# A change to a kernel

A Trainium2 kernel in Tile for eight cores. Each change is traced through the code before it is run; then its result is given, and at the end why.

## The inputs

From the reference program:

~~~python
kernel_name = 'mk_cond_seq_d2_seqx_r2_2882f8'
~~~

The reference program's inputs, by name, type and shape, before any split over the cores:

~~~text
x: bfloat16 [2, 2048, 512]
cond_1024: bfloat16 [2, 512]
L0_cond_w_scale: bfloat16 [512, 512]
L0_cond_w_offset: bfloat16 [512, 512]
L0_cond_wq: bfloat16 [512, 512]
L0_cond_wk: bfloat16 [512, 512]
L0_cond_wv: bfloat16 [512, 512]
L0_cond_wo: bfloat16 [512, 512]
L0_cond_mlp_ln_scale: bfloat16 [512]
L0_cond_w1: bfloat16 [512, 2048]
L0_cond_w2: bfloat16 [2048, 512]
L1_cond_attention_weights: bfloat16 [512, 16]
L1_cond_temperature: bfloat16 [1, 1, 16]
L1_cond_values: bfloat16 [512, 16, 64]
L1_cond_operator: bfloat16 [1024, 512]
L1_cond_ff1: bfloat16 [1024, 512]
L1_cond_ff1_bias: bfloat16 [1, 1, 512]
L1_cond_ff2: bfloat16 [512, 512]
L1_cond_ff2_bias: bfloat16 [1, 1, 512]
L1_cond_ln_gamma: bfloat16 [512]
L1_cond_ln_beta: bfloat16 [512]
~~~

## The kernel

This version passes the check below.

~~~python
import numpy as np
import concourse.bass as bass
from concourse import mybir
dt = mybir.dt
F32, F16, BF16, I32 = dt.float32, dt.float16, dt.bfloat16, dt.int32
AF = mybir.ActivationFunctionType
ALU = mybir.AluOpType
AX = mybir.AxisListType
PSUM = bass.MemoryType.PSUM
GROUPS = [list(range(8))]
ET = mybir.EngineType
DELTA = 70.0
QSCALE = float(1.0 / np.sqrt(512.0))
GELU_C = float(np.sqrt(2.0 / np.pi))
def input_shard_spec():
    b = ("core_a",)
    h = ("core_b", "hbm")
    return {
        "x": (b, None, None),
        "cond_1024": (b, None),
        "L0_cond_wq": (None, h),
        "L0_cond_wk": (None, h),
        "L0_cond_wv": (None, h),
        "L1_cond_operator": (("core_a", "core_b", "hbm"), None),
    }
def _tables():
    f16 = np.float16
    inv = 10000.0 ** (-np.arange(0, 32, 2, dtype=np.float64) / 32)
    pos = (np.arange(4)[:, None, None] * 128 + np.arange(4)[None, :, None] * 512
           + np.arange(128)[None, None, :]).reshape(-1)
    grid = inv[:, None] * pos[None, :].astype(np.float64)
    cos = np.tile(np.repeat(np.cos(grid), 2, axis=0), (4, 1))
    sin = np.tile(np.repeat(np.sin(grid), 2, axis=0), (4, 1))
    cs = np.stack([cos, sin], axis=1).astype(f16)
    ident = np.eye(128, dtype=f16)
    rot = np.zeros((128, 128), f16)
    for i in range(0, 128, 2):
        rot[i + 1, i] = -1.0
        rot[i, i + 1] = 1.0
    tri = np.concatenate([np.triu(np.ones((128, 128))), np.ones((128, 128))], axis=1)
    c16 = np.concatenate([ident, rot, tri], axis=1).astype(f16)
    sel = np.zeros((16, 1024), f16)
    for h in range(16):
        sel[h, 64 * h:64 * h + 64] = 1.0
    percore = np.zeros((8, 128, 20), np.float32)
    for r in range(8):
        percore[r, :, 0:4] = (r % 4) * 512 + 1 + np.arange(4)[None, :] * 128 + np.arange(128)[:, None]
        for s in range(8):
            same = s // 4 == r // 4
            percore[r, :, 4 + s] = 1.0 if same and s < r else 0.0
            percore[r, :, 12 + s] = 0.0 if same else -3.0e38
    pads = np.zeros((2, 32, 4096), f16)
    pads[0, 0] = 1.0
    return cs, c16, sel, percore, pads
class Timeline:
    def __init__(self):
        self.at = {}
    def add(self, base, steps):
        for off, f in steps:
            self.at.setdefault(base + off, []).append(f)
    def run(self, hs):
        for f in self.at.pop(hs, []):
            f()
    def rest(self):
        for hs in sorted(self.at):
            self.run(hs)
def kernel(tc, ins, outs):
    nc = tc.nc
    out = outs[0]
    V, S, G, T, SY = nc.vector, nc.scalar, nc.gpsimd, nc.tensor, nc.sync
    cs_t, c16, sel, percore, pads_t = _tables()
    pads_d = nc.inline_tensor(pads_t, "pads_t")
    cs_d, c16_d = nc.inline_tensor(cs_t, "cs_t"), nc.inline_tensor(c16, "c16_t")
    sel_d, pc_d = nc.inline_tensor(sel, "sel_t"), nc.inline_tensor(percore, "pc_t")
    with (
        tc.sbuf_pool(name="w", bufs=1) as wp,
        tc.sbuf_pool(name="act", bufs=1) as ap,
        tc.sbuf_pool(name="tmp", bufs=2) as tp,
        tc.sbuf_pool(name="pt", bufs=3) as ptp,
        tc.tile_pool(name="ps_s", bufs=2, space=PSUM) as pss,
        tc.tile_pool(name="ps_y", bufs=1, space=PSUM) as psy,
        tc.tile_pool(name="ps_m", bufs=2, space=PSUM) as psm,
    ):
        def mps(dtype=F32):
            return psm.tile([128, 512], dtype, tag="m", name="m_ps")
        order = tc.manual_schedule(engines={ET.PE, ET.Activation, ET.DVE, ET.SP, ET.Pool})
        order.__enter__()
        xr = ins["x"][0].rearrange("(r c p) d -> c p r d", r=4, c=4, p=128)
        xall = ap.tile([128, 4, 4, 512], BF16, name="xall", tag="xt")
        xt = [xall[:, tb] for tb in range(4)]
        SY.dma_start(out=xt[0], in_=xr[0])
        wqkv = wp.tile([128, 4, 384], BF16, name="wqkv", tag="wqkv")
        condT = wp.tile([128, 4], BF16, name="condT")
        wso = wp.tile([128, 8, 512], BF16, name="wso", tag="wso")
        c16s = wp.tile([128, 512], F16, name="c16s")
        css = wp.tile([128, 2, 2048], F16, name="css", tag="cs")
        S.dma_start(out=condT[:], in_=ins["cond_1024"][0].rearrange("(t p) -> p t", p=128))
        S.dma_start(out=c16s[:], in_=c16_d[:])
        SY.dma_start(out=wso[:, 0:4, :], in_=ins["L0_cond_w_scale"].rearrange("(t p) n -> p t n", p=128))
        for i, n in enumerate(("k", "q", "v")):
            S.dma_start(out=wqkv[:, :, 128 * i:128 * i + 128],
                        in_=ins["L0_cond_w" + n].rearrange("(t p) n -> p t n", p=128))
        SY.dma_start(out=wso[:, 4:8, :], in_=ins["L0_cond_w_offset"].rearrange("(t p) n -> p t n", p=128))
        SY.dma_start(out=css[:, :, 0:512], in_=cs_d[:, :, 0:512])
        SY.dma_start(out=xt[1], in_=xr[1])
        for tb in range(2, 4):
            SY.dma_start(out=xt[tb], in_=xr[tb])
        for tb in range(1, 4):
            SY.dma_start(out=css[:, :, 512 * tb:512 * tb + 512], in_=cs_d[:, :, 512 * tb:512 * tb + 512])
        ident, rot, tri = c16s[:, 0:128], c16s[:, 128:256], c16s[:, 256:512]
        def loadw(ap_, shape, name, tag=None, pieces=1):
            t = wp.tile(shape, BF16, name=name, **({"tag": tag} if tag else {}))
            src, n = ap_.rearrange("(t p) n -> p t n", p=128), shape[1] // pieces
            return t, [lambda i=i: G.dma_start(out=t[:, n * i:n * i + n], in_=src[:, n * i:n * i + n])
                       for i in range(pieces)]
        def small_loads():
            d = {}
            steps = []
            for key, src, shape, tag, pieces in (
                    ("wo", ins["L0_cond_wo"], [128, 4, 512], None, 1),
                    ("w1", ins["L0_cond_w1"], [128, 4, 2048], "w1", 4),
                    ("w2", ins["L0_cond_w2"], [128, 16, 512], "w2", 4),
                    ("aw", ins["L1_cond_attention_weights"], [128, 4, 16], None, 1),
                    ("ff2", ins["L1_cond_ff2"], [128, 4, 512], None, 1)):
                d[key], st = loadw(src, shape, key, tag, pieces)
                steps += st
            d["sels"] = wp.tile([16, 1024], F16, name="sels")
            steps.append(lambda: G.dma_start(out=d["sels"][:], in_=sel_d[:]))
            def colvec(ap1, n, name):
                t = wp.tile([128, n], BF16, name=name)
                f = wp.tile([128, n], F32, name=name + "f")
                steps.append(lambda: G.dma_start(out=t[:], in_=ap1.rearrange("(t p) -> p t", p=128)))
                casts.append(lambda: G.tensor_copy(out=f[:], in_=t[:]))
                return f
            casts = []
            d["lnsc"] = colvec(ins["L0_cond_mlp_ln_scale"], 4, "lnsc")
            d["f1b"] = colvec(ins["L1_cond_ff1_bias"][0, 0], 4, "f1b")
            tmpb = wp.tile([128, 16], BF16, name="tmpb")
            steps.append(lambda: G.dma_start(out=tmpb[:], in_=ins["L1_cond_temperature"][0].broadcast_to([128, 16])))
            d["temp"] = tmpb
            rows = wp.tile([128, 3, 512], BF16, name="rows", tag="wqkv")
            def rowvec(ap1, i):
                steps.append(lambda: G.dma_start(
                    out=rows[:, i, :], in_=ap1.rearrange("(o n) -> o n", o=1).broadcast_to([128, 512])))
                return rows[:, i, :]
            d["f2b"] = rowvec(ins["L1_cond_ff2_bias"][0, 0], 0)
            d["gam"] = rowvec(ins["L1_cond_ln_gamma"], 1)
            d["bet"] = rowvec(ins["L1_cond_ln_beta"], 2)
            return d, steps + casts
        def late_loads(d):
            st = []
            def piece(i):
                if i == 0:
                    d["ff1"], a = loadw(ins["L1_cond_ff1"], [128, 8, 512], "ff1", "wso", 2)
                    d["val"], b = loadw(ins["L1_cond_values"].rearrange("d h k -> d (h k)"), [128, 4, 1024], "val",
                                        "cs", 2)
                    st.extend(a + b)
                st[i]()
            return [lambda i=i: piece(i) for i in range(4)]
        def sp_loads(d):
            pid = SY.partition_id()
            d["xo"] = ap.tile([128, 4, 512], BF16, name="xo")
            SY.dma_start(out=d["xo"][:], in_=ins["x"][0, bass.ds((pid % 4) * 512, 512), :]
                         .rearrange("(t p) d -> p t d", p=128))
            d["pcs"] = wp.tile([128, 20], F32, name="pcs")
            SY.dma_start(out=d["pcs"][:], in_=pc_d[bass.ds(pid, 1)].rearrange("a p f -> (a p) f"))
            d["opT"] = wp.tile([128, 4, 128], BF16, name="opT")
            SY.dma_start_transpose(out=d["opT"][:], in_=ins["L1_cond_operator"][:, :])
        gb = (V.partition_id() // 4) * 4
        ones = wp.tile([128, 32], BF16, name="ones")
        V.memset(ones[:], 1.0)
        eps5 = wp.tile([128, 1], F32, name="eps5")
        V.memset(eps5[:], 1e-5)
        eps6 = wp.tile([128, 1], F32, name="eps6")
        V.memset(eps6[:], 1e-6)
        kp = ap.tile([128, 2, 2048], F16, name="kp", tag="kp")
        qpall = ap.tile([128, 4, 2, 512], F16, name="qpall")
        qp = [qpall[:, j] for j in range(4)]
        for i, t in enumerate((kp, qpall)):
            for hh in range(2):
                G.dma_start(out=t[64 * hh + 32:64 * hh + 64].rearrange("p a b -> p (a b)" if i == 0 else "p a b c -> p (a b c)"),
                            in_=pads_d[i])
        ysend = [ap.tile([128, 8, 128], F16, name=f"ysend{j}") for j in range(2)] * 2
        yrecv = [ap.tile([128, 8, 128], F16, name=f"yrecv{j}") for j in range(4)]
        v16 = ap.tile([128, 16, 128], BF16, name="v16")
        def rsqrt_newton(dst, var, n, eps, its=2, V=V):
            v = tp.tile([128, n], F32, name="nw_v")
            i = tp.tile([128, n], I32, name="nw_i")
            a = tp.tile([128, n], F32, name="nw_a")
            nc.vector.tensor_scalar(v[:], var, eps, None, op0=ALU.add)
            nc.vector.tensor_single_scalar(i[:], v[:].bitcast(I32), 1, op=ALU.logical_shift_right)
            nc.vector.tensor_scalar(dst.bitcast(I32), i[:], -1, 1597463007, op0=ALU.mult, op1=ALU.add)
            for _ in range(its):
                V.tensor_tensor(out=a[:], in0=dst, in1=dst, op=ALU.mult)
                V.tensor_tensor(out=a[:], in0=a[:], in1=v[:], op=ALU.mult)
                V.tensor_scalar(a[:], a[:], -0.5, 1.5, op0=ALU.mult, op1=ALU.add)
                V.tensor_tensor(out=dst, in0=dst, in1=a[:], op=ALU.mult)
        D = {}
        xn, xnT = {}, {}
        def ln_dve_stats(tb):
            st = tp.tile([128, 4, 6], F32, name="st")
            mv = tp.tile([128, 4, 2], F32, name="mv")
            rstd = tp.tile([128, 4], F32, name="rstd")
            def stat(t):
                V.bn_stats(out=st[:, t, :], in_=xt[tb][:, t, :])
                V.bn_aggr(out=mv[:, t, :], in_=st[:, t, :])
            def fin():
                rsqrt_newton(rstd[:], mv[:, :, 1], 4, 1e-5)
                xn[tb] = tp.tile([128, 4, 512], F16, name="xn", tag="g4")
            def apply(t):
                V.tensor_scalar(xn[tb][:, t, :], xt[tb][:, t, :], mv[:, t, 0:1], rstd[:, t:t + 1],
                                op0=ALU.subtract, op1=ALU.mult)
            return ([lambda t=t: stat(t) for t in range(4)] + [fin]
                    + [lambda t=t: apply(t) for t in range(4)])
        def ln_early(tb, n_dve):
            st = tp.tile([128, 4, 6], F32, name="st")
            mv = tp.tile([128, 4, 2], F32, name="mv")
            sx = tp.tile([128, 4], F32, name="sx")
            sxx = tp.tile([128, 4], F32, name="sxx")
            m2 = tp.tile([128, 4], F32, name="m2")
            rstd = tp.tile([128, 4], F32, name="rstd")
            nmr = tp.tile([128, 4], F32, name="nmr")
            def stat(t):
                if t < n_dve:
                    V.bn_stats(out=st[:, t, :], in_=xt[tb][:, t, :])
                    V.bn_aggr(out=mv[:, t, :], in_=st[:, t, :])
                    return
                junk = tp.tile([128, 512], BF16, name="junk", tag="h2")
                S.activation(junk[:], xt[tb][:, t, :], AF.Copy, accum_out=sx[:, t:t + 1])
                S.activation(junk[:], xt[tb][:, t, :], AF.Square, accum_out=sxx[:, t:t + 1])
            def fin():
                c = slice(n_dve, 4)
                V.tensor_scalar(mv[:, c, 0], sx[:, c], 1.0 / 512, None, op0=ALU.mult)
                V.tensor_tensor(out=m2[:, c], in0=mv[:, c, 0], in1=mv[:, c, 0], op=ALU.mult)
                V.scalar_tensor_tensor(out=mv[:, c, 1], in0=sxx[:, c], scalar=1.0 / 512, in1=m2[:, c],
                                       op0=ALU.mult, op1=ALU.subtract)
                S.activation(rstd[:], mv[:, :, 1], AF.Sqrt, bias=eps5[:])
                V.reciprocal(out=rstd[:], in_=rstd[:])
                V.scalar_tensor_tensor(out=nmr[:], in0=mv[:, :, 0], scalar=-1.0, in1=rstd[:], op0=ALU.mult, op1=ALU.mult)
                xn[tb] = tp.tile([128, 4, 512], F16, name="xn", tag="g4")
            def apply(t, act):
                if act:
                    S.activation(xn[tb][:, t, :], xt[tb][:, t, :], AF.Identity, scale=rstd[:, t:t + 1],
                                 bias=nmr[:, t:t + 1])
                else:
                    V.tensor_scalar(xn[tb][:, t, :], xt[tb][:, t, :], mv[:, t, 0:1], rstd[:, t:t + 1],
                                    op0=ALU.subtract, op1=ALU.mult)
            return stat, fin, apply
        def xbar(tb):
            xnT[tb] = tp.tile([128, 4, 512], F16, name="xnT")
            for t in range(4):
                SY.dma_start_transpose(out=xnT[tb][:, :, 128 * t:128 * t + 128], in_=xn[tb][:, t, :])
        warm = wp.tile([128, 1], F32, name="warm")
        S.activation(warm[:], eps5[:], AF.Sqrt)
        stat0, fin0, apply0 = ln_early(0, 3)
        stat1, fin1, apply1 = ln_early(1, 0)
        for t in (3, 0, 1, 2):
            stat0(t)
        so_ps = mps()
        so = wp.tile([128, 8], F32, name="so")
        off16 = wp.tile([128, 4, 1], F16, name="off16")
        w16 = wp.tile([128, 4, 384], F16, name="w16")
        ob = wp.tile([128, 2], F32, name="ob")
        obv = wp.tile([128, 128], F32, name="obv")
        def cond_mm(i):
            for m in range(4):
                for k in range(4):
                    T.matmul(so_ps[:, 4 * i + m:4 * i + m + 1], lhsT=wso[:, 4 * i + k, 128 * m:128 * m + 128],
                             rhs=condT[:, k:k + 1], start=(k == 0), stop=(k == 3))
        cond_mm(0)
        fin0()
        for t in range(4):
            apply0(t, t == 3)
        V.tensor_copy(out=so[:, 0:4], in_=so_ps[:, 0:4])
        for k in range(4):
            V.tensor_scalar(w16[:, k, :], wqkv[:, k, :], so[:, k:k + 1], None, op0=ALU.mult)
        xnT[0] = tp.tile([128, 4, 512], F16, name="xnT")
        for d in range(4):
            tps = psy.tile([128, 512], F16, name="t_ps", tag=("z_ps" if d % 2 else "y_ps"))
            for t in range(4):
                T.transpose(tps[:, 128 * t:128 * t + 128], xn[0][:, t, 128 * d:128 * d + 128], ident)
            if d % 2:
                V.tensor_copy(out=xnT[0][:, d, :], in_=tps[:])
            else:
                S.copy(xnT[0][:, d, :], tps[:])
        cond_mm(1)
        V.tensor_copy(out=off16[:, :, 0], in_=so_ps[:, 4:8])
        ob_ps = mps()
        for i in range(2):
            for k in range(4):
                T.matmul(ob_ps[:, 128 + i:129 + i], lhsT=wqkv[:, k, 128 * i:128 * i + 128], rhs=off16[:, k, :],
                         start=(k == 0), stop=(k == 3))
        for k in range(4):
            T.matmul(ob_ps[:, 0:128], lhsT=off16[:, k, :].broadcast_to([128, 128]), rhs=wqkv[:, k, 256:384],
                     start=(k == 0), stop=(k == 3))
        V.tensor_copy(out=ob[:, 0:1], in_=ob_ps[:, 128:129])
        V.tensor_scalar(ob[:, 1:2], ob_ps[:, 129:130], QSCALE, None, op0=ALU.mult)
        V.tensor_copy(out=obv[:], in_=ob_ps[:, 0:128])
        def qkv(tb, early=False):
            blk = slice(512 * tb, 512 * tb + 512)
            raw = {}
            st = []
            def proj(i):
                ps = mps()
                for k in range(4):
                    T.matmul(ps[:], lhsT=w16[:, k, 128 * i:128 * i + 128], rhs=xnT[tb][:, k, :],
                             start=(k == 0), stop=(k == 3))
                raw[i] = tp.tile([128, 512], F16, name="raw", tag="u0")
                if early:
                    S.activation(raw[i][:], ps[:], AF.Identity, scale=QSCALE if i else 1.0, bias=ob[:, i:i + 1])
                else:
                    V.tensor_scalar(raw[i][:], ps[:], QSCALE if i else 1.0, ob[:, i:i + 1], op0=ALU.mult, op1=ALU.add)
            def rope(i):
                ps = mps()
                T.matmul(ps[:], lhsT=rot, rhs=raw[i][:], start=True, stop=True)
                t1 = tp.tile([128, 512], F16, name="t1", tag="u1")
                t2 = tp.tile([128, 512], F16, name="t2", tag="u2")
                (V if early else G).tensor_tensor(out=t1[:], in0=raw[i][:], in1=css[:, 0, blk], op=ALU.mult)
                V.tensor_tensor(out=t2[:], in0=ps[:], in1=css[:, 1, blk], op=ALU.mult)
                raw[i] = tp.tile([128, 512], F16, name="kq", tag="kq")
                V.tensor_tensor(out=raw[i][:], in0=t1[:], in1=t2[:], op=ALU.add)
            def pad(i, h):
                hh, p = h % 2, h // 2
                if i:
                    G.tensor_copy(out=qp[tb][64 * hh:64 * hh + 32, p, :], in_=raw[i][32 * h:32 * h + 32, :])
                else:
                    G.tensor_copy(out=kp[64 * hh:64 * hh + 32, p, blk], in_=raw[i][32 * h:32 * h + 32, :])
            vps = {}
            def vproj(t0):
                if t0 == 0:
                    vps[0] = mps()
                for t in (t0, t0 + 1):
                    for k in range(4):
                        T.matmul(vps[0][:, 128 * t:128 * t + 128], lhsT=xnT[tb][:, k, 128 * t:128 * t + 128],
                                 rhs=w16[:, k, 256:384], start=(k == 0), stop=(k == 3))
            def vout():
                V.tensor_tensor(out=v16[:, 4 * tb:4 * tb + 4, :], in0=vps[0][:].rearrange("p (a b) -> p a b", a=4),
                                in1=obv[:].rearrange("p (o b) -> p o b", o=1).broadcast_to([128, 4, 128]), op=ALU.add)
            def pads(i):
                for h in range(4):
                    if early and h < 3:
                        hh, p = h % 2, h // 2
                        dst = qp[tb][64 * hh:64 * hh + 32, p, :] if i else kp[64 * hh:64 * hh + 32, p, blk]
                        if h == 2 and i:
                            S.copy(dst, raw[i][32 * h:32 * h + 32, :])
                        else:
                            V.tensor_copy(out=dst, in_=raw[i][32 * h:32 * h + 32, :])
                    else:
                        pad(i, h)
            return [(0, lambda: proj(0)), (1, lambda: proj(1)), (2, lambda: rope(0)), (3, lambda: rope(1)),
                    (3, lambda: pads(0)), (4, lambda: vproj(0)), (5, lambda: vproj(2)), (5, vout), (5, lambda: pads(1))
                    ] if not early else [(0, lambda: proj(0)), (0, lambda: proj(1)), (0, lambda: rope(0)),
                                         (0, lambda: pads(0)), (0, lambda: rope(1)), (0, lambda: pads(1)),
                                         (0, lambda: vproj(0)), (0, lambda: vproj(2)), (0, vout)]
        def rowmax(j):
            mx = tp.tile([128, 4, 4], F32, name="mx")
            cn = tp.tile([128, 4, 4], F16, name="cn")
            def one(r, h):
                ps = mps()
                hh, p = h % 2, h // 2
                T.matmul(ps[:], lhsT=qp[j][64 * hh:64 * hh + 64, p, 128 * r:128 * r + 128],
                         rhs=kp[64 * hh:64 * hh + 64, p, 0:512], start=True, stop=True)
                V.reduce_max(mx[:, r, h:h + 1], ps[:], axis=AX.X)
            def fin():
                if j == 0:
                    cz = tp.tile([128, 4, 4, 32], F16, name="cz", tag="x1")
                    G.memset(cz[:], 0.0)
                    V.tensor_scalar(cz[:, :, :, 0], mx[:], -1.0, -DELTA, op0=ALU.mult, op1=ALU.add)
                    ps = mps()
                    for r in range(4):
                        T.matmul(ps[:, 128 * r:128 * r + 128], lhsT=cz[:, r].rearrange("p a b -> p (a b)"), rhs=ident,
                                 start=True, stop=True)
                    for h in range(4):
                        hh, p = h % 2, h // 2
                        (S.copy if p else V.tensor_copy)(qp[0][64 * hh + 32:64 * hh + 33, p, :], ps[32 * h:32 * h + 1, :])
                    return
                V.tensor_scalar(cn[:], mx[:], -1.0, -DELTA, op0=ALU.mult, op1=ALU.add)
                ps = mps()
                for r in range(4):
                    T.matmul(ps[0:4, 128 * r:128 * r + 128], lhsT=cn[:, r, :], rhs=ident, start=True, stop=True)
                crow = tp.tile([4, 512], F16, name="crow", tag="h2T")
                V.tensor_copy(out=crow[:], in_=ps[0:4, :])
                for h in range(4):
                    hh, p = h % 2, h // 2
                    SY.dma_start(out=qp[j][64 * hh + 32:64 * hh + 33, p, :], in_=crow[h:h + 1, :])
            return [lambda r=r, h=h: one(r, h) for h in range(4) for r in range(4)] + [fin]
        for _, f in qkv(0, early=True):
            f()
        for t in range(4):
            stat1(t)
        rm = rowmax(0)
        for f in rm[:8]:
            f()
        fin1()
        for t in range(4):
            apply1(t, True)
        xbar(1)
        for f in rm[8:]:
            f()
        S.activation(warm[:], eps5[:], AF.Exp)
        pts, ysum = {}, {}
        def scores(j, kt, p):
            if p == 0:
                pts[j, kt] = ptp.tile([128, 4, 512], BF16, name="pt")
            ps = pss.tile([128, 1024], F32, tag="s", name="s_ps")
            for hh in range(2):
                T.matmul(ps[:, 512 * hh:512 * hh + 512], lhsT=kp[64 * hh:64 * hh + 64, p, 128 * kt:128 * kt + 128],
                         rhs=qp[j][64 * hh:64 * hh + 64, p, :], start=True, stop=True)
            S.activation(pts[j, kt][:, 2 * p:2 * p + 2, :].rearrange("p a b -> p (a b)"), ps[:], AF.Exp)
        def pv(j, kt, which):
            if kt == 0 and which == 0:
                ysum[j] = (psy.tile([128, 512], F32, name="y_ps"), psy.tile([128, 512], F32, name="z_ps"))
            acc = ysum[j][which]
            for h in range(4):
                T.matmul(acc[32 * h:32 * h + 32, :], lhsT=(ones[:] if which else v16[:, kt, 32 * h:32 * h + 32]),
                         rhs=pts[j, kt][:, h, :], start=(kt == 0), stop=(kt == 15), tile_position=(0, 32 * h))
        st_ = {}
        def norm(j, last=False):
            y_ps, z_ps = ysum[j]
            rs = tp.tile([128, 512], F32, name="rs", tag="rs")
            ys = tp.tile([128, 512], F32, name="ys", tag="rs")
            def take():
                V.tensor_copy(out=rs[:], in_=z_ps[:])
                V.tensor_copy(out=ys[:], in_=y_ps[:])
            def piece(r):
                c = slice(128 * r, 128 * r + 128)
                V.reciprocal(out=rs[:, c], in_=rs[:, c])
            def scale(src):
                V.tensor_tensor(out=ysend[j][:, bass.ds(gb, 4), :], in0=src[:].rearrange("p (a b) -> p a b", a=4),
                                in1=rs[:].rearrange("p (a b) -> p a b", a=4), op=ALU.mult)
            if last:
                V.reciprocal(out=rs[:], in_=z_ps[:])
                scale(y_ps)
                send(j)
                return []
            take()
            return [(r, lambda r=r: piece(r)) for r in range(4)] + [(4, lambda: scale(ys)), (4, lambda: send(j))]
        def send(j):
            inc = cc.remote_dma_broadcast_einops(yrecv[j][:], ysend[j][:], remote_sem=cc.sems[j],
                                                 rearrange="R p S f -> S p R f")
            cc.wait_inc(cc.sems[j], inc, acquire=[yrecv[j][:]])
        x2b = ap.tile([128, 4, 512], BF16, name="x2b")
        x2T = ap.tile([128, 4, 512], BF16, name="x2T")
        att = ap.tile([128, 4, 16], F32, name="att")
        amax = ap.tile([16, 4], F32, name="amax")
        stat = ap.tile([128, 20], F32, name="stat")
        x2f = ap.tile([128, 4, 512], F16, name="x2f")
        def mlp(j, last):
            L = {}
            def s_wo():
                yT = tp.tile([128, 4, 128], F16, name="yT", tag="yT")
                V.tensor_copy(out=yT[:], in_=yrecv[j][:, bass.ds(gb, 4), :])
                ps = mps()
                for g in range(4):
                    T.matmul(ps[:], lhsT=yT[:, g, :], rhs=D["wo"][:, g, :], start=(g == 0), stop=(g == 3))
                L["x1"] = tp.tile([128, 512], F32, name="x1", tag="x1")
                V.tensor_tensor(out=L["x1"][:], in0=ps[:], in1=D["xo"][:, j, :], op=ALU.add)
            def s_ln():
                x1 = L["x1"]
                st2 = tp.tile([128, 6], F32, name="st2")
                mv2 = tp.tile([128, 2], F32, name="mv2")
                V.bn_stats(out=st2[:], in_=x1[:])
                V.bn_aggr(out=mv2[:], in_=st2[:])
                rstd2 = tp.tile([128, 1], F32, name="rstd2")
                if last:
                    S.activation(rstd2[:], mv2[:, 1:2], AF.Sqrt, bias=eps5[:])
                    V.reciprocal(out=rstd2[:], in_=rstd2[:])
                else:
                    rsqrt_newton(rstd2[:], mv2[:, 1:2], 1, 1e-5, V=G)
                L["mv"], L["rstd"] = mv2, rstd2
            def s_h2():
                x1, mv2, rstd2 = L["x1"], L["mv"], L["rstd"]
                L["x1f"] = tp.tile([128, 512], F32, name="x1f", tag="x1f")
                G.tensor_tensor(out=L["x1f"][:], in0=x1[:], in1=D["f2b"], op=ALU.add)
                L["h2"] = tp.tile([128, 512], F16, name="h2", tag="h2")
                V.tensor_scalar(L["h2"][:], x1[:], mv2[:, 0:1], rstd2[:], op0=ALU.subtract, op1=ALU.mult)
            def s_tr():
                tps = mps(F16)
                for d in range(4):
                    T.transpose(tps[:, 128 * d:128 * d + 128], L["h2"][:, 128 * d:128 * d + 128], ident)
                L["h2T"] = tp.tile([128, 4, 128], F16, name="h2T", tag="h2T")
                for d in range(4):
                    V.tensor_scalar(L["h2T"][:, d, :], tps[:, 128 * d:128 * d + 128], D["lnsc"][:, d:d + 1], None,
                                    op0=ALU.mult)
                L["gT"] = tp.tile([128, 16, 128], BF16, name="gT", tag="g4")
                if not last:
                    L["ub"] = tp.tile([128, 2048], F16, name="ub", tag="xnT")
            def s_w1(f4, half):
                if half == 0:
                    L["u"] = mps()
                ps = L["u"]
                for f in (2 * half, 2 * half + 1):
                    for d in range(4):
                        T.matmul(ps[:, 128 * f:128 * f + 128],
                                 lhsT=D["w1"][:, d, 128 * (4 * f4 + f):128 * (4 * f4 + f) + 128],
                                 rhs=L["h2T"][:, d, :], start=(d == 0), stop=(d == 3))
                if half == 0:
                    return
                dst = L["gT"][:, 4 * f4:4 * f4 + 4, :].rearrange("p a b -> p (a b)")
                if last:
                    S.activation(dst, ps[:], AF.Gelu_apprx_tanh)
                    return
                V.tensor_copy(out=L["ub"][:, 512 * f4:512 * f4 + 512], in_=ps[:])
            def s_gelu():
                S.activation(L["gT"][:].rearrange("p a b -> p (a b)"), L["ub"][:], AF.Gelu_apprx_tanh)
            def s_w2(f4):
                if f4 == 0:
                    L["o"] = mps()
                for f in range(4 * f4, 4 * f4 + 4):
                    T.matmul(L["o"][:], lhsT=L["gT"][:, f, :], rhs=D["w2"][:, f, :], start=(f == 0), stop=(f == 15))
            def s_x2():
                V.tensor_tensor(out=x2b[:, j, :], in0=L["o"][:], in1=L["x1"][:], op=ALU.add)
            def s_x2f():
                V.tensor_tensor(out=x2f[:, j, :], in0=L["o"][:], in1=L["x1f"][:], op=ALU.add)
            def s_x2t():
                tps = mps(BF16)
                for d in range(4):
                    T.transpose(tps[:, 128 * d:128 * d + 128], x2b[:, j, 128 * d:128 * d + 128], identb[:])
                V.tensor_copy(out=x2T[:, :, 128 * j:128 * j + 128], in_=tps[:].rearrange("p (a b) -> p a b", a=4))
            def s_cum():
                ps = mps()
                for d in range(4):
                    o = ps[:, 128 * d:128 * d + 128]
                    for i in range(j + 1):
                        T.matmul(o, lhsT=x2b[:, i, 128 * d:128 * d + 128],
                                 rhs=tri[:, 0:128] if i == j else tri[:, 128:256], start=(i == 0), stop=(i == j))
                L["cx"] = tp.tile([128, 4, 128], BF16, name="cx", tag="yT")
                cxf = L["cx"][:].rearrange("p a b -> p (a b)")
                (S.copy if last else V.tensor_copy)(cxf, ps[:])
                if last:
                    V.tensor_copy(out=stat[:, 0:4], in_=ps[:].rearrange("p (a b) -> p a b", a=4)[:, :, 127])
            def s_val(m0):
                ps = mps()
                for m in range(4):
                    for d in range(4):
                        T.matmul(ps[:, 128 * m:128 * m + 128],
                                 lhsT=D["val"][:, d, 128 * (m0 + m):128 * (m0 + m) + 128],
                                 rhs=L["cx"][:, d, :], start=(d == 0), stop=(d == 3))
                dst = cum[m0 // 4][:, :, 128 * j:128 * j + 128]
                src = ps[:].rearrange("p (a b) -> p a b", a=4)
                if last and m0:
                    S.copy(dst, src)
                else:
                    V.tensor_copy(out=dst, in_=src)
            def s_att():
                ps = mps()
                for d in range(4):
                    T.matmul(ps[0:16, 0:128], lhsT=D["aw"][:, d, :], rhs=x2T[:, d, 128 * j:128 * j + 128],
                             start=(d == 0), stop=(d == 3))
                for d in range(4):
                    T.matmul(ps[:, 128:144], lhsT=x2T[:, d, 128 * j:128 * j + 128], rhs=D["aw"][:, d, :],
                             start=(d == 0), stop=(d == 3))
                V.reduce_max(amax[:, j:j + 1], ps[0:16, 0:128], axis=AX.X)
                V.tensor_copy(out=att[:, j, :], in_=ps[:, 128:144])
            def s_stat():
                am = tp.tile([16, 1], F32, name="am")
                V.reduce_max(am[:], amax[:], axis=AX.X)
                am2 = tp.tile([16, 16], F32, name="am2")
                V.tensor_scalar(am2[:], ident[0:16, 0:16], am[:], None, op0=ALU.mult)
                ps = mps()
                T.matmul(ps[:, 0:16], lhsT=ones32[0:16, :], rhs=am2[:], start=True, stop=True)
                V.tensor_copy(out=stat[:, 4:20], in_=ps[:, 0:16])
                inc = cc.remote_dma_broadcast_einops(stats[:], stat[:], remote_sem=cc.sems[4], repeat="R p f -> S p R f")
                cc.wait_inc(cc.sems[4], inc, acquire=[stats[:]])
            def s_w1f(f4):
                s_w1(f4, 0)
                s_w1(f4, 1)
            if last:
                steps = [s_wo, s_ln, s_h2, s_tr] + [lambda f4=f4: s_w1f(f4) for f4 in range(4)]
                steps += [lambda: S.activation(warm[:], eps5[:], AF.Exp)]
                steps += [lambda f4=f4: s_w2(f4) for f4 in range(4)]
                return steps + [s_x2, s_x2t, s_cum, s_att, s_stat, s_x2f, lambda: s_val(0), lambda: s_val(4)]
            if j == 2:
                off = (0, 1, 4, 5, 7, 8, 9, 10, 12, 14, 15, 16, 17, 18, 18, 19, 19, 20, 21, 21)
            else:
                off = (0, 1, 5, 6, 8, 10, 12, 14, 16, 18, 20, 22, 24, 26, 26, 27, 28, 29, 30, 31)
            steps = [s_wo, s_ln, s_h2, s_tr] + [lambda f4=f4: s_w1f(f4) for f4 in range(4)] + [s_gelu]
            steps += [lambda f4=f4: s_w2(f4) for f4 in range(4)]
            steps += [s_x2, s_x2f, s_x2t, s_cum, lambda: s_val(0), lambda: s_val(4), s_att]
            return list(zip(off, steps))
        identb = wp.tile([128, 128], BF16, name="identb")
        G.tensor_copy(out=identb[:], in_=ident)
        cumt = ap.tile([128, 8, 512], F32, name="cumt", tag="xt")
        cum = [cumt[:, 0:4], cumt[:, 4:8]]
        for j in range(2):
            G.memset(ysend[j][:], 0.0)
        stats = ap.tile([128, 8, 20], F32, name="stats")
        ones32 = wp.tile([16, 128], F32, name="ones32")
        V.memset(ones32[:], 1.0)
        wof = ap.tile([128, 8, 512], BF16, name="wof")
        wofm = tp.tile([128, 512], BF16, name="wofm", tag="u0")
        f1c = wp.tile([128, 4], F32, name="f1c")
        def fuse_w(part):
            ps = mps()
            if part == 0:
                for k in range(4):
                    T.matmul(ps[:], lhsT=D["opT"][:, k, :], rhs=D["ff1"][:, 4 + k, :], start=(k == 0), stop=(k == 3))
                V.tensor_copy(out=wofm[:], in_=ps[:])
            else:
                for m in range(4):
                    for k in range(4):
                        T.matmul(ps[:, m:m + 1], lhsT=D["ff1"][:, 4 + k, 128 * m:128 * m + 128],
                                 rhs=condT[:, k:k + 1], start=(k == 0), stop=(k == 3))
                V.tensor_tensor(out=f1c[:], in0=ps[:, 0:4], in1=D["f1b"][:], op=ALU.add)
        line = Timeline()
        line.add(0, qkv(1))
        l2, l3 = ln_dve_stats(2), ln_dve_stats(3)
        line.add(0, [(i // 2, f) for i, f in enumerate(l2)] + [(4, lambda: xbar(2))])
        line.add(5, [(i // 2, f) for i, f in enumerate(l3)] + [(4, lambda: xbar(3))])
        line.add(8, qkv(2))
        line.add(15, qkv(3))
        line.add(10, [(i, f) for i, f in enumerate(rowmax(1))])
        def open_coll():
            st_["coll"] = tc.collective(replica_groups=GROUPS, sems=6,
                                        shared_outs=[y[:] for y in yrecv] + [stats[:], wof[:]])
            return st_["coll"].__enter__()
        def fuse_send():
            fuse_w(0)
            inc = cc.remote_dma_broadcast_einops(wof[:], wofm[:], remote_sem=cc.sems[5], repeat="R p f -> S p R f")
            cc.wait_inc(cc.sems[5], inc, acquire=[wof[:]])
            fuse_w(1)
        line.add(10, [(0, lambda: sp_loads(D))])
        dl, steps = small_loads()
        D.update(dl)
        line.add(4, list(enumerate(steps)))
        line.add(25, list(enumerate(late_loads(D))))
        for hs in range(128):
            j, kt, p = hs // 32, (hs % 32) // 2, hs % 2
            if hs == 30:
                cc = open_coll()
            if hs == 44:
                fuse_send()
            scores(j, kt, p)
            if hs >= 3 and p == 1:
                n = (hs - 3) // 2
                pv(n // 16, n % 16, 0)
                pv(n // 16, n % 16, 1)
            if hs >= 32 and hs % 32 == 1:
                line.add(hs + 1, norm(j - 1))
                line.add(hs + (11 if j < 3 else 9), mlp(j - 1, False))
                if j < 3:
                    line.add(hs + 2, [(i + i // 2, f) for i, f in enumerate(rowmax(j + 1))])
            line.run(hs)
        for which in range(2):
            pv(3, 15, which)
        norm(3, True)
        line.rest()
        for f in mlp(3, True):
            f()
        st_["coll"].__exit__(None, None, None)
        fps = [pss.tile([128, 1024], F32, tag="s", name="f_ps") for _ in range(2)]
        fm = [fps[m // 2][:, 512 * (m % 2):512 * (m % 2) + 512] for m in range(4)]
        for m in range(4):
            for k in range(4):
                T.matmul(fm[m], lhsT=D["ff1"][:, k, 128 * m:128 * m + 128], rhs=x2T[:, k, :], start=(k == 0), stop=False)
        pcs = D["pcs"]
        gm8 = tp.tile([128, 8, 16], F32, name="gm8")
        V.tensor_tensor(out=gm8[:], in0=stats[:, :, 4:20],
                        in1=pcs[:, 12:20].rearrange("p (r o) -> p r o", o=1).broadcast_to([128, 8, 16]), op=ALU.add)
        gm = tp.tile([128, 16], F32, name="gm")
        V.reduce_max(gm[:], gm8[:].rearrange("p r h -> p h r"), axis=AX.X)
        def rowb(t2d):
            return t2d.rearrange("p (o h) -> p o h", o=1).broadcast_to([128, 4, 16])
        e = tp.tile([128, 4, 16], F32, name="e")
        V.tensor_tensor(out=e[:], in0=att[:], in1=rowb(gm[:]), op=ALU.subtract)
        V.tensor_tensor(out=e[:], in0=e[:], in1=rowb(D["temp"][:]), op=ALU.mult)
        S.activation(e[:], e[:], AF.Exp)
        pm = tp.tile([128, 4, 8], F32, name="pm")
        V.tensor_tensor(out=pm[:], in0=stats[:, :, 0:4].rearrange("p r d -> p d r"),
                        in1=pcs[:, 4:12].rearrange("p (o r) -> p o r", o=1).broadcast_to([128, 4, 8]), op=ALU.mult)
        pref = tp.tile([128, 4], F32, name="pref")
        V.reduce_sum(pref[:], pm[:], axis=AX.X)
        pp = tp.tile([128, 4, 2], BF16, name="pp")
        V.tensor_copy(out=pp[:, :, 0], in_=pref[:])
        V.tensor_tensor(out=pp[:, :, 1], in0=pref[:], in1=pp[:, :, 0], op=ALU.subtract)
        pv_ps = mps()
        for m in range(8):
            for d in range(4):
                T.matmul(pv_ps[:, 2 * m:2 * m + 2], lhsT=D["val"][:, d, 128 * m:128 * m + 128], rhs=pp[:, d, :],
                         start=(d == 0), stop=(d == 3))
        den = tp.tile([128, 4, 16], F32, name="den")
        V.tensor_tensor(out=den[:], in0=e[:], in1=pcs[:, 0:4].rearrange("p (t o) -> p t o", o=1).broadcast_to([128, 4, 16]),
                        op=ALU.mult)
        V.tensor_scalar(den[:], den[:], 1e-30, None, op0=ALU.add)
        V.reciprocal(out=den[:], in_=den[:])
        rat = tp.tile([128, 4, 16], BF16, name="rat")
        V.tensor_tensor(out=rat[:], in0=e[:], in1=den[:], op=ALU.mult)
        rt_ps = mps(BF16)
        for t in range(4):
            T.transpose(rt_ps[0:16, 128 * t:128 * t + 128], rat[:, t, :], identb[:])
        ratT = tp.tile([16, 512], BF16, name="ratT", tag="u0")
        V.tensor_copy(out=ratT[:], in_=rt_ps[0:16, :])
        pcol = tp.tile([128, 8], F32, name="pcol")
        V.reduce_sum(pcol[:], pv_ps[:, 0:16].rearrange("p (m o) -> p m o", o=2), axis=AX.X)
        ao = wp.tile([128, 8, 512], BF16, name="ao", tag="cs")
        rps = {}
        def ratio_b(m):
            rps[m] = mps()
            T.matmul(rps[m][:], lhsT=D["sels"][:, 128 * m:128 * m + 128], rhs=ratT[:], start=True, stop=True)
            V.scalar_tensor_tensor(out=ao[:, m, :], in0=cum[m // 4][:, m % 4, :], scalar=pcol[:, m:m + 1], in1=rps[m][:],
                                   op0=ALU.add, op1=ALU.mult)
        ratio_b(0)
        ratio_b(1)
        for k in range(8):
            if k < 6:
                ratio_b(k + 2)
            for m in range(4):
                T.matmul(fm[m], lhsT=wof[:, k, 128 * m:128 * m + 128], rhs=ao[:, k, :], start=False, stop=(k == 7))
        rT = ap.tile([128, 4, 512], BF16, name="rT", tag="kp")
        for m in range(4):
            if m % 2:
                V.tensor_scalar(rT[:, m, :], fm[m], f1c[:, m:m + 1], 0.0, op0=ALU.add, op1=ALU.max)
            else:
                S.activation(rT[:, m, :], fm[m], AF.Relu, bias=f1c[:, m:m + 1])
        ov = out.rearrange("b (r t p) d -> p (b r) t d", r=4, t=4, p=128)
        fall2 = [wp.tile([128, 2, 8, 512], BF16, name=f"fall{i}", tag=f"w{i + 1}") for i in range(2)]
        falls = [fall2[t // 2][:, t % 2] for t in range(4)]
        with tc.collective(replica_groups=GROUPS, sems=4, shared_outs=[f[:] for f in fall2]) as c2:
            Z = {}
            def stage_a(t):
                ps = (psy.tile([128, 512], F32, name="o_ps", tag=("y_ps" if t % 2 else "z_ps")) if t < 2 else mps())
                for k in range(4):
                    T.matmul(ps[:], lhsT=rT[:, k, 128 * t:128 * t + 128], rhs=D["ff2"][:, k, :], start=(k == 0), stop=False)
                T.matmul(ps[:], lhsT=ident, rhs=x2f[:, t, :], start=False, stop=True)
                st3 = tp.tile([128, 6], F32, name="st3")
                mv3 = tp.tile([128, 2], F32, name="mv3")
                rstd3 = tp.tile([128, 1], F32, name="rstd3")
                V.bn_stats(out=st3[:], in_=ps[:])
                V.bn_aggr(out=mv3[:], in_=st3[:])
                S.activation(rstd3[:], mv3[:, 1:2], AF.Sqrt, bias=eps6[:])
                Z[t] = ps, mv3, rstd3
            def stage_b(t):
                ps, mv3, rstd3 = Z[t]
                nmr3 = tp.tile([128, 1], F32, name="nmr3")
                V.reciprocal(out=rstd3[:], in_=rstd3[:])
                V.scalar_tensor_tensor(out=nmr3[:], in0=mv3[:, 0:1], scalar=-1.0, in1=rstd3[:], op0=ALU.mult, op1=ALU.mult)
                xh = tp.tile([128, 512], F16, name="xh", tag="u2")
                S.activation(xh[:], ps[:], AF.Identity, scale=rstd3[:], bias=nmr3[:])
                Z[t] = xh
            def stage_c(t):
                xh = Z[t]
                V.tensor_tensor(out=xh[:], in0=xh[:], in1=D["gam"], op=ALU.mult)
                fin = tp.tile([128, 512], BF16, name="fin", tag="u1")
                V.tensor_tensor(out=fin[:], in0=xh[:], in1=D["bet"], op=ALU.add)
                inc = c2.remote_dma_broadcast_einops(falls[t], fin[:], remote_sem=c2.sems[t], repeat="R p f -> S p R f")
                c2.wait_inc(c2.sems[t], inc, acquire=[falls[t]])
            S.activation(warm[:], eps5[:], AF.Sqrt)
            stage_a(0)
            stage_a(1)
            stage_b(0)
            stage_a(2)
            stage_b(1)
            stage_c(0)
            stage_a(3)
            stage_b(2)
            stage_c(1)
            stage_b(3)
            stage_c(2)
            stage_c(3)
            for t in range(4):
                SY.dma_start(out=ov[:, 0:4, t, :], in_=falls[t][:, 0:4, :])
                S.dma_start(out=ov[:, 4:8, t, :], in_=falls[t][:, 4:8, :])
        order.__exit__(None, None, None)
~~~

## The check

Each version is built for the chip and then run in the instruction-level simulator with its race detector on. The run must end, and the outputs must be finite and agree with the reference within bounds. A version can fail by a data race, a semaphore race, a deadlock, NaN or inf, wrong values, a read of memory that it has not written, or a refusal by the build. The simulator fills memory that was never written with NaN and refuses most reads of bytes that still belong to an earlier tile. Tile gives a tile its slot at its first write; tiles of one tag take their slots in the order in which the code first writes them, while other ready work may be reordered; a deadlock over slots is found when the kernel is built.

## Change 1, to the kernel above

~~~diff
--- before.py
+++ after.py
@@ -10,6 +10,7 @@
 GROUPS = [list(range(8))]
 ET = mybir.EngineType
 DELTA = 70.0
+SUM_LIMIT = 1e32
 QSCALE = float(1.0 / np.sqrt(512.0))
 GELU_C = float(np.sqrt(2.0 / np.pi))
 def input_shard_spec():
@@ -415,13 +416,70 @@
                 T.matmul(acc[32 * h:32 * h + 32, :], lhsT=(ones[:] if which else v16[:, kt, 32 * h:32 * h + 32]),
                          rhs=pts[j, kt][:, h, :], start=(kt == 0), stop=(kt == 15), tile_position=(0, 32 * h))
         st_ = {}
+        def true_max_block(j):
+            mxa = tp.tile([128, 4, 4, 2], F32, name="mxa")
+            mxt = tp.tile([128, 4, 4], F32, name="mxt")
+            cz = tp.tile([128, 4, 4, 32], F16, name="czf", tag="x1")
+            for h in range(4):
+                hh, p = h % 2, h // 2
+                V.memset(qp[j][64 * hh + 32:64 * hh + 33, p, :], 0.0)
+            w = pss.tile([128, 1024], F32, tag="s", name="w_ps")
+            acc = pss.tile([128, 1024], F32, tag="s", name="acc_ps")
+            for h in range(4):
+                hh, p = h % 2, h // 2
+                for r in range(4):
+                    for c in range(2):
+                        for i in range(2):
+                            n = 1024 * c + 512 * i
+                            T.matmul(w[:, 512 * i:512 * i + 512], lhsT=qp[j][64 * hh:64 * hh + 64, p, 128 * r:128 * r + 128],
+                                     rhs=kp[64 * hh:64 * hh + 64, p, n:n + 512], start=True, stop=True)
+                        V.reduce_max(mxa[:, r, h, c:c + 1], w[:], axis=AX.X)
+            V.reduce_max(mxt[:].rearrange("p a b -> p (a b)"), mxa[:].rearrange("p a b c -> p (a b) c"), axis=AX.X)
+            V.memset(cz[:], 0.0)
+            V.tensor_scalar(cz[:, :, :, 0], mxt[:], -1.0, None, op0=ALU.mult)
+            for r in range(4):
+                T.matmul(w[:, 128 * r:128 * r + 128], lhsT=cz[:, r].rearrange("p a b -> p (a b)"), rhs=ident,
+                         start=True, stop=True)
+            for h in range(4):
+                hh, p = h % 2, h // 2
+                V.tensor_copy(out=qp[j][64 * hh + 32:64 * hh + 33, p, :], in_=w[32 * h:32 * h + 1, 0:512])
+            pt = ptp.tile([128, 4, 512], BF16, name="pt")
+            for kt in range(16):
+                for p in range(2):
+                    for hh in range(2):
+                        T.matmul(w[:, 512 * hh:512 * hh + 512], lhsT=kp[64 * hh:64 * hh + 64, p, 128 * kt:128 * kt + 128],
+                                 rhs=qp[j][64 * hh:64 * hh + 64, p, :], start=True, stop=True)
+                    S.activation(pt[:, 2 * p:2 * p + 2, :].rearrange("p a b -> p (a b)"), w[:], AF.Exp)
+                for which in range(2):
+                    for h in range(4):
+                        T.matmul(acc[32 * h:32 * h + 32, 512 * which:512 * which + 512],
+                                 lhsT=(ones[:] if which else v16[:, kt, 32 * h:32 * h + 32]),
+                                 rhs=pt[:, h, :], start=(kt == 0), stop=(kt == 15), tile_position=(0, 32 * h))
+            rf = tp.tile([128, 512], F32, name="rf", tag="x1f")
+            V.reciprocal(out=rf[:], in_=acc[:, 512:1024])
+            V.tensor_tensor(out=ysend[j][:, bass.ds(gb, 4), :], in0=acc[:, 0:512].rearrange("p (a b) -> p a b", a=4),
+                            in1=rf[:].rearrange("p (a b) -> p a b", a=4), op=ALU.mult)
         def norm(j, last=False):
             y_ps, z_ps = ysum[j]
             rs = tp.tile([128, 512], F32, name="rs", tag="rs")
             ys = tp.tile([128, 512], F32, name="ys", tag="rs")
+            bad = tp.tile([1, 1], I32, name="bad")
+            def range_check(src):
+                sm = tp.tile([128, 1], F32, name="sm")
+                okb = tp.tile([128, 1], BF16, name="okb")
+                V.reduce_max(sm[:], src[:], axis=AX.X)
+                V.tensor_scalar(okb[:], sm[:], SUM_LIMIT, None, op0=ALU.is_le)
+                ps = mps()
+                T.matmul(ps[0:1, 0:1], lhsT=okb[:], rhs=ones[:, 0:1], start=True, stop=True)
+                V.tensor_scalar(bad[:], ps[0:1, 0:1], 127.5, None, op0=ALU.is_lt)
+            def redo_if_bad():
+                fl = nc.values_load(bad[0:1, 0:1], engines=[ET.PE, ET.Activation, ET.DVE], min_val=0, max_val=1)
+                with tc.If(fl > 0):
+                    true_max_block(j)
             def take():
                 V.tensor_copy(out=rs[:], in_=z_ps[:])
                 V.tensor_copy(out=ys[:], in_=y_ps[:])
+                range_check(rs)
             def piece(r):
                 c = slice(128 * r, 128 * r + 128)
                 V.reciprocal(out=rs[:, c], in_=rs[:, c])
@@ -429,12 +487,15 @@
                 V.tensor_tensor(out=ysend[j][:, bass.ds(gb, 4), :], in0=src[:].rearrange("p (a b) -> p a b", a=4),
                                 in1=rs[:].rearrange("p (a b) -> p a b", a=4), op=ALU.mult)
             if last:
+                range_check(z_ps)
                 V.reciprocal(out=rs[:], in_=z_ps[:])
                 scale(y_ps)
+                redo_if_bad()
                 send(j)
                 return []
             take()
-            return [(r, lambda r=r: piece(r)) for r in range(4)] + [(4, lambda: scale(ys)), (4, lambda: send(j))]
+            return [(r, lambda r=r: piece(r)) for r in range(4)] + [(4, lambda: scale(ys)), (4, redo_if_bad),
+                                                                    (4, lambda: send(j))]
         def send(j):
             inc = cc.remote_dma_broadcast_einops(yrecv[j][:], ysend[j][:], remote_sem=cc.sems[j],
                                                  rearrange="R p S f -> S p R f")
~~~

### Trace

1. Hunks in order.
   - Hunk 1 adds the constant `SUM_LIMIT = 1e32`.
   - Hunk 2 adds `true_max_block(j)`. It uses both slots of PSUM tag "s" (`w`, `acc`, two banks each), one "pt" slot, tags "x1" (`czf`) and "x1f" (`rf`), new tags `mxa` and `mxt`, and the buffers `qp[j]`, `kp`, `v16`, `ysend[j]`.
   - In `norm` it adds `bad`, `range_check` (tags `sm`, `okb`, one "m" bank) and `redo_if_bad` (a register load on PE, Activation and DVE, then a `tc.If`). `take` now calls `range_check(rs)`.
   - Hunk 3 puts `range_check(z_ps)` and `redo_if_bad()` into the last path, and the redo between `scale(ys)` and `send(j)` in the others.

2. Who writes the operands of `range_check`? In `take`, `rs` is copied from `z_ps` just before, and `piece` overwrites it with the reciprocal only later, from `line`. `z_ps` is written in all 128 partitions: `acc[32 * h:32 * h + 32, :]` for h = 0..3, each with M = 32 from `ones[:]` [128,32]. So `sm` reads written, unreciprocated sums. In the last path the check reads `z_ps` before the reciprocal, which writes `rs` and not `z_ps`. The operands close.

3. What number comes out? Each score carries -max(first 512 keys) - 70. The maximal key among those 512 contributes about e^-70 = 4e-31, and a sum above 1e32 needs a score about 143 above that maximum. With q and k projected from layer-normed `x`, and `QSCALE`, that is not expected. Then `okb` = 1.0 in 128 partitions, the matmul [128,1] by [128,1] gives 128.0, and `128.0 < 127.5` is 0, so `bad` = 0. All these values are exact in bf16 and fp32, and 0 lies within `min_val=0, max_val=1`. A NaN in `sm` would compare false and give 1.

4. Are the operands legal? `reduce_max` runs on VectorE along the free axis. The matmul output is one fp32 element in a bank, as the existing N = 1 `condT` products are. The VectorE read of `ps[0:1, 0:1]` is a single PSUM input with its int32 result in SBUF. `bad` has one partition, and its load reads `bad[0:1, 0:1]`. No GpSimd instruction touches PSUM.

5. Can the extra `mps()` deadlock the two "m" slots? `take` runs at hs = 33, 65, 97.
   - At 33 no `mlp` has begun (the first base is 44) and `qkv(3)` ended at 15 + 5 = 20, so both slots can be freed.
   - At 65, `mlp(0)` is in `s_w2` (offsets 18 to 24, hs 62 to 68), so `L["o"]` holds one slot until hs 70. The range check needs only the other, and its reader follows at once.
   - At 97, `mlp(1)` has base 76 and holds `L["o"]` from 94 to 102. Again one slot is left.
   - After hs 127, `mlp(2)` from base 106 has finished at offset 21.
   `rowmax` already rotates through the remaining slot while `L["o"]` is held, and each of its tiles is read before the next. No cycle forms.

6. Can the slots inside the If be obtained? For j = 0 the redo runs at hs = 33 + 1 + 4 = 38, after `scores(1, 3, 0)`. Live "pt" tiles: `pts[1,2]` is whole but its `pv` comes at hs 39, and `pts[1,3]` is half written. `pts[1,1]` was used at hs 37, n = (37-3)//2 = 17. So two of three slots are held and the third serves `pt`. The same phase holds at 70 and 102; after hs 127 all are free.
   Tag "s": every score tile is read by its Exp before the redo, so two slots serve `w` and `acc`, with no third request inside.
   "x1" and "x1f" have two slots. At hs 70, `mlp(0)`'s `s_x2` and `s_x2f` (44 + 26) were added to the timeline at hs 33 and so run before the redo added at 65. Even if they were live, each would hold one slot. The slots close.

7. Does `tag="x1"` or "x1f" grow a pool? `czf` is 4·4·32·2 = 1024 bytes against 2048; `rf` is 2048 against 2048. New tags `mxa` (128 bytes), `mxt` (64), `sm`, `okb`, `bad` (32 each padded) cost 288·2 = 576 bytes per partition. The pools come to roughly 204,100 bytes (w 69.6 KB, act 74.8, tmp 47.5, pt 12.3) against about 208 KiB. That leaves over 8 KB, and 576 fits. PSUM stays at 4 + 2 + 2 = 8 banks.

8. Would the redo body be legal when built, though not run? `w` is written in halves of 512 fp32, each in one bank, with `start=True`. `acc` halves are separate banks, and the four column groups are separate quadrants, so the four `start` flags do not clear each other; the Trainium skill's PSUM page puts the zero region at bank times written quadrants. In `V.tensor_tensor` one input is PSUM (`acc`), the other SBUF (`rf`). `V.tensor_copy` into `qp[j][64 * hh + 32:...]` starts at partitions 32 or 96. Shapes agree: `mxt` viewed as [128,16] against `mxa` as [128,16,2]. The body uses only T, S and V, the engines given to `values_load`.

9. Does the redo break later readers of `qp[j]`? All scores of block j have been issued by `norm(j)`, and `rowmax(j+1)` touches `qp[j+1]`. For `ysend[j]`, both writers precede `send(j)` in program order, on VectorE, and Tile tracks the dependency. A shared `ysend` (j and j+2) is written again 64 half-steps later, as before.

10. Can the flag be read early? `bad` is an ordinary tile, written by VectorE and read by the register load, so Tile orders it. The chain at hs 33 is DVE copy, DVE reduce, DVE compare, PE matmul, DVE compare; the load follows at hs 38. Each engine meets its part in program order under `manual_schedule`, so no circular wait arises.

11. How the If fits inside `tc.manual_schedule` and the collective opened at hs 30 is not printed. Semaphore accounting on the skipped branch belongs to the builder too. Pool and SP have no instruction inside the block and no copy of `fl`; whether the builder wants one is not shown.

12. Weighing. No fault was found in data, slots, banks or shapes. With ordinary inputs every If is skipped and the numbers stay the same. The riskiest new access is the register read of `bad`, closed by `V.tensor_scalar(bad[:], ps[0:1, 0:1], 127.5, None, op0=ALU.is_lt)`, which writes it before. The remaining doubt is a builder refusal or hang around the conditional. The forecast is a pass.

Verdict before the run: it passes the check (chance of passing: 68 in 100).

### Result

The version passed the check.

## Why change 1 passed

A near version deadlocked:

~~~text
concourse.bass_interp.DeadlockException: Deadlock detected!
Tile pt_1367 (needed by I-1154, BassTileConditionalBlock from kernel.py::477) is waiting for a slot of tag 'pt' (without tag= or offset=, a tile's tag is its name) of pool 'pt' (bufs=3); only 2 of that tag's slots are held (by pt_1114, pt_1136), but this control-flow block can't start until as many are free as its body uses.
If the tiles on a line above must be live at the same time, raise bufs= for their tag or give some of them another tag.
[cut]
~~~

From that version to this one (the hunks that bear on the fault; one other is left out):

~~~diff
--- before.py
+++ after.py
@@ -424,31 +424,31 @@
                 hh, p = h % 2, h // 2
                 V.memset(qp[j][64 * hh + 32:64 * hh + 33, p, :], 0.0)
+            w = pss.tile([128, 1024], F32, tag="s", name="w_ps")
+            acc = pss.tile([128, 1024], F32, tag="s", name="acc_ps")
             for h in range(4):
                 hh, p = h % 2, h // 2
                 for r in range(4):
-                    for c in range(4):
-                        ps = mps()
-                        T.matmul(ps[:], lhsT=qp[j][64 * hh:64 * hh + 64, p, 128 * r:128 * r + 128],
-                                 rhs=kp[64 * hh:64 * hh + 64, p, 512 * c:512 * c + 512], start=True, stop=True)
-                        V.reduce_max(mxa[:, r, h, c:c + 1], ps[:], axis=AX.X)
+                    for c in range(2):
+                        for i in range(2):
+                            n = 1024 * c + 512 * i
+                            T.matmul(w[:, 512 * i:512 * i + 512], lhsT=qp[j][64 * hh:64 * hh + 64, p, 128 * r:128 * r + 128],
+                                     rhs=kp[64 * hh:64 * hh + 64, p, n:n + 512], start=True, stop=True)
+                        V.reduce_max(mxa[:, r, h, c:c + 1], w[:], axis=AX.X)
             V.reduce_max(mxt[:].rearrange("p a b -> p (a b)"), mxa[:].rearrange("p a b c -> p (a b) c"), axis=AX.X)
             V.memset(cz[:], 0.0)
             V.tensor_scalar(cz[:, :, :, 0], mxt[:], -1.0, None, op0=ALU.mult)
-            ps = mps()
             for r in range(4):
-                T.matmul(ps[:, 128 * r:128 * r + 128], lhsT=cz[:, r].rearrange("p a b -> p (a b)"), rhs=ident,
+                T.matmul(w[:, 128 * r:128 * r + 128], lhsT=cz[:, r].rearrange("p a b -> p (a b)"), rhs=ident,
                          start=True, stop=True)
             for h in range(4):
                 hh, p = h % 2, h // 2
-                V.tensor_copy(out=qp[j][64 * hh + 32:64 * hh + 33, p, :], in_=ps[32 * h:32 * h + 1, :])
-            acc = pss.tile([128, 1024], F32, tag="s", name="acc_ps")
+                V.tensor_copy(out=qp[j][64 * hh + 32:64 * hh + 33, p, :], in_=w[32 * h:32 * h + 1, 0:512])
+            pt = ptp.tile([128, 4, 512], BF16, name="pt")
             for kt in range(16):
-                pt = ptp.tile([128, 4, 512], BF16, name="pt")
                 for p in range(2):
                     for hh in range(2):
-                        ps = mps()
-                        T.matmul(ps[:], lhsT=kp[64 * hh:64 * hh + 64, p, 128 * kt:128 * kt + 128],
+                        T.matmul(w[:, 512 * hh:512 * hh + 512], lhsT=kp[64 * hh:64 * hh + 64, p, 128 * kt:128 * kt + 128],
                                  rhs=qp[j][64 * hh:64 * hh + 64, p, :], start=True, stop=True)
-                        S.activation(pt[:, 2 * p + hh, :], ps[:], AF.Exp)
+                    S.activation(pt[:, 2 * p:2 * p + 2, :].rearrange("p a b -> p (a b)"), w[:], AF.Exp)
                 for which in range(2):
                     for h in range(4):
~~~

The easiest place to break is the slot count of tag `pt` at the `tc.If`.

The message gives the rule: a control-flow block "can't start until as many are free as its body uses". For j = 0 the redo runs at hs = 38. The loop calls `scores(1, 3, 0)` first. `pv` ran for `pts[1,1]` at hs 37, and p = 0 at 38 issues no `pv`. So `pts[1,2]` is waiting for its `pv` and `pts[1,3]` is half written: two of `bufs=3` are held. Their next uses come after the block in program order, so the block cannot wait for them. The phase is the same at hs 70 and 102.

The near version called `pt = ptp.tile(...)` inside `for kt in range(16)`. Its body therefore asked for more than the one free slot, and the build stopped with two slots held, "by pt_1114, pt_1136". These are likely the two tiles above.

This version has one `pt = ptp.tile([128, 4, 512], BF16, name="pt")` before the loop and rewrites it for all 16 kt. One free slot suffices.

The same rewrite replaces the rotating `mps()` tiles with one `w`. With `acc`, the body takes two "s" slots, and both are free because each score tile has been read by its Exp. The message names only `pt`. With the check's inputs the flag is expected to be 0, so the redo's arithmetic is likely not run.

The trace in hindsight. The forecast was right. Step 6 decided it: "two of three slots are held and the third serves `pt`". That matches the near version's message. The step counted one `pt` and two "s" tiles in the body, but did not state that this block must find free slots for the tiles that its body first writes before it starts; the message supplies that for `pt`.

One number in step 9 is false in part: the 64 half-steps between two writes of a shared `ysend` hold for j = 0 (hs 38 to 102), but block 1 writes at hs 70 and block 3 right after hs 127, about 58 later. The change does not move these writes, so the conclusion stands.

Step 11 rested on unprinted builder behaviour: the If under `manual_schedule`, the open collective and `fl` on three engines. The pass settles that the build accepts this and that the simulated run ends. It does not settle the redo's values if the branch was skipped, nor the chip's behaviour.

To carry over. When a conditional block is added among live rotating tiles, count for each tag the slots its body uses against those free at that point in program order. A tile allocated inside a loop in the body can demand more slots than one allocated before it.
